# A change to a kernel

A Trainium2 kernel in raw Bass. Each change is traced through the code before it is run; then its result is given, and at the end why.

## The inputs

From the reference program:

~~~python
kernel_name = 'mk_vit_tower_postln_d1_tok_img1024_r4_6b3ebd'
~~~

The reference program's inputs, by name, type and shape:

~~~text
x: float32 [16, 3, 96, 96]
L0_tok_W_lin: float32 [256, 768]
L0_tok_b_lin: float32 [256]
L0_tok_class_token: float32 [1, 1, 256]
L0_tok_position_embeddings: float32 [1, 37, 256]
L0_attn_Wq: float32 [256, 1024]
L0_attn_Wk: float32 [256, 1024]
L0_attn_Wv: float32 [256, 512]
L0_attn_Wa: float32 [256, 8]
L0_attn_Wb: float32 [256, 8]
L0_attn_Wg: float32 [256, 512]
L0_attn_Wo: float32 [512, 256]
L0_attn_A_log: float32 [8]
L0_attn_dt_bias: float32 [8]
L0_attn_conv_q: float32 [1024, 4]
L0_attn_conv_k: float32 [1024, 4]
L0_attn_conv_v: float32 [512, 4]
L0_attn_o_norm_w: float32 [64]
L0_ffn_weight_q: int8 [256, 256]
L0_ffn_weight_scale: float32 [256]
L0_ffn_bias: float32 [256]
~~~

## The kernel

This version passes the check below. Parts that the changes do not touch are left out, as marked.

~~~python
from contextlib import ExitStack
import numpy as np
import concourse.bass as bass
from concourse import mybir
F32 = mybir.dt.float32
BF16 = mybir.dt.bfloat16
I8 = mybir.dt.int8
I32 = mybir.dt.int32
ALU = mybir.AluOpType
ACT = mybir.ActivationFunctionType
AX = mybir.AxisListType
P = 128
NSEQ, T, TP = 16, 37, 40
NT = NSEQ * TP
SPT = 3
TT = SPT * TP
NTILE = -(-NSEQ // SPT)
NTP = NTILE * TT
D = 256
DC = D // P
NF = 6
NPATCH = T - 1
H, KD, VD = 8, 128, 64
NPAIR = H // 2
KS = 4
BL = 10
NB = TP // BL
HSEQ = NSEQ // 2
HTOK = HSEQ * T
HALF = SPT * TT
EPS_NORM2 = 1e-12
EPS_RMS = 1e-5
EPS_LN = 1e-5
EPS_Q = 1e-6
MAGIC = 12582912.0
NR = (BL - 1) * (BL - 1)
TRI = 2 * BL
C_ID = 0
C_IDB = C_ID + P
C_ME = C_IDB + NT
C_MD = C_ME + NT
C_BO = C_MD + NT
C_LOC = C_BO + TT
C_TI = C_LOC + BL
C_END = C_TI + 2 * NTILE * BL
PART = 32
KPART = 2 * PART + H
LN_STEPS = 2 * SPT + 1
Q_STEPS = SPT + 2
def tiles_of(half):
    return [(n, min(TT, NT - n * TT), (n - half * SPT) * TT) for n in range(half * SPT, (half + 1) * SPT)]
ZEROED = 2 + 2 * 5 + 2 + 4 + 4
def first(pair):
    return isinstance(pair, int) and pair == 0
def last(pair):
    return isinstance(pair, int) and pair == NPAIR - 1
def late(pair):
    return isinstance(pair, int) and pair >= NPAIR - 2
def rows_of(n):
    return min(TT, NT - n * TT)
def vit_layer(nc, xT, wlin, wq, wk, wv, wg, wab, wo, pos, vecs, taps, adt, onw, consts, sels, wffn, fvec, out):
    with ExitStack() as ctx:
        def sb(name, shape, dt=F32):
            return ctx.enter_context(nc.sbuf_tensor(name, shape, dt))
        def bank(name, dt=F32):
            return ctx.enter_context(nc.psum_tensor(name, [P, 2048 // mybir.dt.size(dt)], dt))
        def sem(name):
            return ctx.enter_context(nc.semaphore(name))
# ... lines 69 to 101 left out
        XPW = KS - 1 + NT
        xp = [sb(f"xp{c}", [P, XPW]) for c in range(5)]
        conv = [sb(f"conv{c}", [P, NT]) for c in range(5)]
        kqv = [sb(n, [P, NTP]) for n in ("kTa", "kTb", "qTa", "qTb", "vT")]
        kT, qT, vT = kqv[0:2], kqv[2:4], kqv[4]
        qsq = [sb(f"qsq{h}", [P, NTP]) for h in range(2)]
        gates_sb = [sb(f"gate{j}", [TT, NTILE, 2 * VD]) for j in range(2)]
        def gate_of(pair):
            return gates_sb[last(pair)]
        n2 = sb("n2", [TT, 2 * NTILE])
        n2r = sb("n2r", [TT, 2 * NTILE])
        rk2 = sb("rk2", [TT, 2 * NTILE])
        cs = sb("cs", [TT, 2 * NTILE])
        eq = sb("eq", [TT, NPAIR * 2 * NTILE])
        kn = sb("kn", [TT, 2 * NTILE])
# ... lines 117 to 122 left out
        EM = [EMs[:, h, :, :] for h in range(2)]
# ... lines 124 to 130 left out
        T0 = [sb(f"T0{h}", [TT, NTP]) for h in range(2)]
        ZPs = sb("ZPs", [TT, 2, NTILE, 2, TT])
        ZP = [ZPs[:, h, :, :, :] for h in range(2)]
        R = sb("R", [TT, NTILE, 2, VD])
# ... lines 135 to 141 left out
        OT = sb("OT", [P, NPAIR * NTP])
# ... lines 143 to 175 left out
        PA = [bank("PA0"), bank("PA1")]
        PS = [bank("PS0"), bank("PS1")]
        PR = ctx.enter_context(nc.psum_tensor("PR", [P, 2, 512], F32))
        PRF = PR[:, :, :].rearrange("p b n -> p (b n)")
        PQ = NTILE * NR
        PYV = ctx.enter_context(nc.psum_tensor("PYV", [P, 2, 512], F32))
        PY = [PYV[:, 0, :], PYV[:, 1, :]]
# ... lines 183 to 185 left out
        PX = [in_group(PA, n) if n < SPT else in_group((PR[:, 0, :], PR[:, 1, :]), n) for n in range(NTILE)]
        PF = [in_group(PY, n) for n in range(NTILE)]
        PQT = [PS[n // SPT][:, :].bitcast(BF16)[:, (n % SPT) * DC * TT:(n % SPT + 1) * DC * TT]
# ... lines 189 to 217 left out
        r_made = sem("r_made")
        scores_done = sem("scores_done")
        scores_read = sem("scores_read")
# ... lines 221 to 228 left out
        tri_step = sem("tri_step")
        t0_made = sem("t0_made")
        zp_done = sem("zp_done")
        zp_copied = sem("zp_copied")
        solve_done = sem("solve_done")
        y_made = sem("y_made")
        gate_done = sem("gate_done")
        gate_silu = sem("gate_silu")
        osq_done = sem("osq_done")
        o_step = sem("o_step")
        og_made = sem("og_made")
# ... lines 240 to 242 left out
        ot_copied = sem("ot_copied")
        wo_ready = sem("wo_ready")
# ... lines 245 to 287 left out
        def _(gp):
            gp.memset(hT[:, :, :], 0.0).then_inc(zeroed, 1)
            gp.memset(OT[:, :].rearrange("p (k t) -> p k t", t=NTP)[:, :, NT:], 0.0).then_inc(zeroed, 1)
            for c in range(5):
                gp.memset(xp[c][:, :], 0.0).then_inc(zeroed, 1)
                gp.memset(kqv[c][:, NT:], 0.0).then_inc(zeroed, 1)
            for h in range(2):
                gp.memset(qsq[h][:, NT:], 0.0).then_inc(zeroed, 1)
            for h in range(2):
                gp.memset(Xd[h][:, NT:], 0.0).then_inc(zeroed, 1)
                gp.memset(EM[h][:, :, NT:], 0.0).then_inc(zeroed, 1)
            gp.memset(half_c[:, :], 0.5).then_inc(zeroed, 1)
            gp.memset(mhalf_c[:, :], -0.5).then_inc(zeroed, 1)
            gp.memset(ones[:, :], 1.0).then_inc(zeroed, 1)
            gp.memset(parts[:, :], 0.0).then_inc(zeroed, 1)
            gp.wait_ge(cst_loaded, 16)
            gp.wait_ge(zeroed, ZEROED)
            def off_diagonal(h, v):
                gp.wait_ge(scores_read, v * 8 + 2 * h + 2)
                gp.tensor_tensor(EM[h][:, 0, 0:NT], Xf[h][:, :], mask_e, ALU.mult).then_inc(et_made, 1)
            def k_norm(v):
                gp.wait_ge(blk_step, v * 6 + 3)
                gp.tensor_tensor(kn[:, :], n2[:, :], half_c[:, :], ALU.pow).then_inc(kn_made, 1)
            def o_scale(h, u):
                gp.wait_ge(o_step, u * 4 + 2 * h + 2)
                gp.tensor_tensor(onrm[h][:, :], omean[h][:, :], mhalf_c[:, 0:NTILE], ALU.pow).then_inc(onrm_made, 1)
                gp.wait_ge(onrm_made, u * 2 + h + 1)
                gp.wait_ge(og_made, u * 2 + h + 1)
                gp.tensor_tensor(ogn[:, :, h, :], og[h][:, :, :],
                                 onrm[h][:, :].unsqueeze(2).broadcast_to([TT, NTILE, VD]),
                                 ALU.mult).then_inc(ogn_made, 1)
            def body(u, v):
                if v is not None:
                    off_diagonal(0, v)
                    off_diagonal(1, v)
                    k_norm(v)
                if u is not None:
                    o_scale(0, u)
                    o_scale(1, u)
# ... lines 327 to 346 left out
        def _(act):
# ... lines 348 to 360 left out
            def copy_xp(c, half, w):
                act.wait_ge(proj_done, w * 10 + 2 * c + half + 1)
                if not first(w):
                    act.wait_ge(conv_tap[c], w * 3)
                dst = xp[c][:, KS - 1:XPW].rearrange("p (n t) -> p n t", t=TP)
                act.activation(dst[:, half * HSEQ:(half + 1) * HSEQ, 0:T],
                               PA[half][:, 0:HTOK].rearrange("p (n t) -> p n t", t=T),
                               ACT.Copy).then_inc(xp_copied, 1)
            def tap0(c, w):
                act.wait_ge(xp_copied, w * 10 + 2 * c + 2)
                if not first(w):
                    act.wait_ge(silu_done[c], w)
                act.activation(conv[c][:, 0:NT], xp[c][:, 0:NT], ACT.Copy,
                               scale=tap_sb[:, bass.ds(w * (5 * KS) + c * KS, 1)]).then_inc(conv0_made[c], 1)
            def silu(c, w):
                act.wait_ge(conv_tap[c], w * 3 + 3)
                if not first(w):
                    if c < 4:
                        act.wait_ge(scores_done, w * 8 - 2 + 2 * (c % 2))
                    else:
                        act.wait_ge(vtrans_done, w * 2)
                act.activation(kqv[c][:, 0:NT], conv[c][:, 0:NT], ACT.Silu).then_inc(silu_done[c], 1)
            def square_q(h, v):
                act.wait_ge(silu_done[2 + h], v + 1)
                if not first(v):
                    act.wait_ge(qnorm_done, v)
                act.activation(qsq[h][:, 0:NT], qT[h][:, 0:NT], ACT.Square).then_inc(sq_done, 1)
            def gate_half(half, u):
                act.wait_ge(gate_done, u * 2 + half + 1)
                act.activation(gate_of(u)[:, half * SPT:(half + 1) * SPT, :],
                               PA[half][0:TT, 0:SPT * 2 * VD].rearrange("p (n v) -> p n v", v=2 * VD),
                               ACT.Silu).then_inc(gate_silu, 1)
            def copy_zp(h, j, u):
                act.wait_ge(zp_done, u * 6 + 3 * h + j + 1)
                act.activation(ZP[h][:, 2 * j:2 * j + 2, :, :].rearrange("p n m t -> p (n m t)"),
                               PS[(3 * h + j) % 2][0:TT, 0:4 * TT], ACT.Copy).then_inc(zp_copied, 1)
            def square_o(h, u):
                act.wait_ge(solve_done, u * 8 + 6 + h + 1)
                act.activation(osq[h][:, :, :].rearrange("p n v -> p (n v)"), PY[h][0:TT, 0:NTILE * VD],
                               ACT.Square).then_inc(osq_done, 1)
            def copy_ot(half, u):
                act.wait_ge(otrans_done, u * 2 + half + 1)
                n = HALF if half == 0 else NT - HALF
                act.activation(OT[:, bass.ds(u * NTP + half * HALF, n)], (PS if late(u) else PA)[half][:, 0:n],
                               ACT.Copy).then_inc(ot_copied, 1)
            act.wait_ge(small_loaded, 16 * 5)
            act.activation(expA[:, :], adt_sb[:, 0:1], ACT.Exp).then_inc(alpha_act, 1)
# ... lines 408 to 437 left out
            def body(u, v, w):
                U, V, W = u is not None, v is not None, w is not None
                if W: copy_xp(0, 0, w)
                if U: copy_zp(0, 0, u)
                if U: copy_zp(0, 1, u)
                if W: copy_xp(0, 1, w)
                if U: copy_zp(0, 2, u)
                if U: copy_zp(1, 0, u)
                if V: silu(2, v)
                if U: copy_zp(1, 1, u)
                if U: copy_zp(1, 2, u)
                if U and not W: gate_half(0, u)
                if U and not W: gate_half(1, u)
                if V: square_q(0, v)
                if W: tap0(0, w)
                if V: silu(3, v)
                if W: copy_xp(1, 0, w)
                if V: square_q(1, v)
                if W: copy_xp(1, 1, w)
                if V: silu(4, v)
                if W: tap0(1, w)
                if W: copy_xp(2, 0, w)
                if W: copy_xp(2, 1, w)
                if W: tap0(2, w)
                if U and not W: gate_half(0, v)
                if U and not W: gate_half(1, v)
                if U: square_o(0, u)
                if U: square_o(1, u)
                if U and W: gate_half(0, u)
                if U and W: gate_half(1, u)
                if W: silu(0, w)
                if W: copy_xp(3, 0, w)
                if W: copy_xp(3, 1, w)
                if W: tap0(3, w)
                if W: silu(1, w)
                if W: copy_xp(4, 0, w)
                if W: copy_xp(4, 1, w)
                if U: copy_ot(0, u)
                if U: copy_ot(1, u)
                if W: tap0(4, w)
            body(None, 0, 1)
            with act.Fori(0, NPAIR - 2) as p:
                body(p, p + 1, p + 2)
            body(NPAIR - 2, NPAIR - 1, None)
            for h in range(2):
                for j in range(3):
                    copy_zp(h, j, NPAIR - 1)
            square_o(0, NPAIR - 1)
            square_o(1, NPAIR - 1)
            copy_ot(0, NPAIR - 1)
            copy_ot(1, NPAIR - 1)
            def norm1(n):
                act.wait_ge(nm1_made, n // SPT + 1)
                act.activation(h1[:, n, :], PX[n], ACT.Identity, bias=nm1[:, n:n + 1],
                               scale=rs1[:, n:n + 1]).then_inc(h1_made, 1)
            def rounded(n):
                act.wait_ge(q_step, (n // SPT + 1) * Q_STEPS)
                act.activation(hr[:, n, :], h1[:, n, :], ACT.Copy, bias=MAGIC, scale=rqs[:, n:n + 1]).then_inc(hr_made, 1)
            def integers(n):
                act.wait_ge(hr_made, n + 1)
                act.activation(hq[:, n, :], hr[:, n, :], ACT.Copy, bias=-MAGIC).then_inc(hq_made, 1)
            def norm2(n):
                act.wait_ge(nmr_made, n // SPT + 1)
# ... lines 501 to 517 left out
        def _(dve):
# ... lines 519 to 536 left out
            def tap(c, j, w):
                if j == 1:
                    dve.wait_ge(conv0_made[c], w + 1)
                else:
                    dve.wait_ge(conv_tap[c], w * 3 + j - 1)
                dve.scalar_tensor_tensor(conv[c][:, 0:NT], xp[c][:, j:j + NT],
                                         tap_sb[:, bass.ds(w * (5 * KS) + c * KS + j, 1)],
                                         conv[c][:, 0:NT], ALU.mult, ALU.add).then_inc(conv_tap[c], 1)
# ... lines 545 to 578 left out
            def scan(h, v):
                dve.wait_ge(spread_a_done, v * 2 + h + 1)
                if not first(v):
                    dve.wait_ge(scores_read, v * 8)
                dve.tensor_tensor_scan(dec[h][:, :], PRF[0:TT, 0:NT], idb, 0.0,
                                       ALU.mult, ALU.add).then_inc(decay_scanned, 1)
            def a_half(h, half, v):
                n = HALF if half == 0 else NT - HALF
                k = 2 * h + half
                dve.wait_ge(decay_scanned, v * 2 + h + 1)
                dve.wait_ge(scores_done, v * 8 + k + 1)
                dve.tensor_tensor(Xf[h][:, half * HALF:half * HALF + n], PS[k % 2][0:TT, 0:n],
                                  dec[h][:, half * HALF:half * HALF + n], ALU.mult).then_inc(scores_read, 1)
            def own_block(h, v):
                dve.wait_ge(scores_read, v * 8 + 2 * h + 2)
                dve.tensor_tensor(Xd[h][:, 0:NT], Xf[h][:, :], mask_d, ALU.mult).then_inc(xd_made, 1)
            def gather(h, v):
                dve.wait_ge(xd_made, v * 2 + h + 1)
                dve.tensor_reduce(xg[:, h, :, :], Xd[h][:, :].rearrange("p (n b m) -> p n m b", b=SPT * NB, m=BL),
                                  AX.X, ALU.add).then_inc(xg_made, 1)
            def m_half(h, half, v):
                n = HALF if half == 0 else NT - HALF
                k = 4 + 2 * h + half
                dve.wait_ge(scores_done, v * 8 + k + 1)
                dve.tensor_tensor(EM[h][:, 1, half * HALF:half * HALF + n], PS[k % 2][0:TT, 0:n],
                                  dec[h][:, half * HALF:half * HALF + n], ALU.mult).then_inc(scores_read, 1)
            def block_scales(v):
                b = v * 6
                dve.wait_ge(xg_made, v * 2 + 2)
                dve.tensor_tensor(xgd[:, :, :], xg[:, :, :, :].rearrange("p h n m -> p (h n) m"),
                                  place.unsqueeze(1).broadcast_to([TT, 2 * NTILE, BL]), ALU.mult).then_inc(blk_step, 1)
                dve.wait_ge(blk_step, b + 1)
                dve.tensor_reduce(n2r[:, :], xgd[:, :, :], AX.X, ALU.add).then_inc(blk_step, 1)
                dve.wait_ge(blk_step, b + 2)
                dve.tensor_scalar(n2[:, :], n2r[:, :], EPS_NORM2, None, ALU.max).then_inc(blk_step, 1)
                dve.wait_ge(blk_step, b + 3)
                dve.reciprocal(rk2[:, :], n2[:, :]).then_inc(blk_step, 1)
                dve.wait_ge(blk_step, b + 4)
                dve.tensor_tensor(cs[:, :].rearrange("p (h n) -> p h n", h=2), rk2[:, :].rearrange("p (h n) -> p h n", h=2),
                                  beta[:, :, bass.ds(v * 2, 2)].rearrange("p n h -> p h n"), ALU.mult).then_inc(blk_step, 1)
                dve.wait_ge(blk_step, b + 5)
                dve.tensor_tensor(xgc[:, :, :, :].rearrange("p h n m -> p (h n) m"),
                                  xg[:, :, :, :].rearrange("p h n m -> p (h n) m"),
                                  cs[:, :].unsqueeze(2).broadcast_to([TT, 2 * NTILE, BL]), ALU.mult).then_inc(blk_step, 1)
            def q_norm(v):
                dve.wait_ge(qnorm_done, v + 1)
                dve.tensor_scalar(eq[:, bass.ds(v * (2 * NTILE), 2 * NTILE)], PR[0:TT, 1, PQ:PQ + 2 * NTILE],
                                  EPS_NORM2, EPS_RMS, ALU.max, ALU.mult).then_inc(eq_made, 1)
            def spread(h, v):
                dve.wait_ge(blk_step, v * 6 + 6)
                dve.tensor_tensor(spr[h][:, :].rearrange("p (n m u) -> p n m u", m=BL - 1, u=BL - 1),
                                  xgc[:, h, :, 1:BL].unsqueeze(3).broadcast_to([TT, NTILE, BL - 1, BL - 1]),
                                  place[:, 0:BL - 1].unsqueeze(1).unsqueeze(1).broadcast_to([TT, NTILE, BL - 1, BL - 1]),
                                  ALU.mult).then_inc(spread_made, 1)
            def sub_start(v):
                if not first(v):
                    dve.wait_ge(t0_made, v * 2)
                dve.tensor_copy(tri[:, :, :, :].rearrange("p h n u -> p (h n u)"), tri_init).then_inc(tri_step, 1)
            def sub_product(m, v):
                entries = PR[0:TT, :, 0:NTILE * NR].rearrange("p h (n m u) -> p h n m u", m=BL - 1, u=BL - 1)[:, :, :, m - 1, 0:m]
                dve.wait_ge(rep_done, v * 2 + 2)
                dve.wait_ge(tri_step, v * TRI + 2 * (BL - m) - 1)
                dve.tensor_tensor(tmp[:, :, :, 0:m], entries, tri[:, :, :, m:m + 1].broadcast_to([TT, 2, NTILE, m]),
                                  ALU.mult).then_inc(tri_step, 1)
            def sub_difference(m, v):
                dve.wait_ge(tri_step, v * TRI + 2 * (BL - m))
                dve.tensor_tensor(tri[:, :, :, 0:m], tri[:, :, :, 0:m], tmp[:, :, :, 0:m], ALU.subtract).then_inc(tri_step, 1)
            def sub_end(v):
                dve.wait_ge(tri_step, v * TRI + TRI - 1)
                dve.tensor_tensor(tric[:, :, :, :].rearrange("p h n u -> p (h n) u"),
                                  tri[:, :, :, :].rearrange("p h n u -> p (h n) u"),
                                  cs[:, :].unsqueeze(2).broadcast_to([TT, 2 * NTILE, BL]), ALU.mult).then_inc(tri_step, 1)
            def expand(h, v):
                if h == 0:
                    dve.wait_ge(tri_step, v * TRI + TRI)
                dve.tensor_tensor(T0[h][:, :].rearrange("p (n b u) -> p n b u", b=SPT * NB, u=BL),
                                  tric[:, h, :, :].unsqueeze(2).broadcast_to([TT, NTILE, SPT * NB, BL]),
                                  block_ones.rearrange("p (b u) -> p b u", u=BL).unsqueeze(1).broadcast_to(
                                      [TT, NTILE, SPT * NB, BL]), ALU.mult).then_inc(t0_made, 1)
            def rhs(half, v):
                if half == 0:
                    dve.wait_ge(kn_made, v + 1)
                    if not first(v):
                        dve.wait_ge(y_made, v * 6)
                dve.wait_ge(vtrans_done, v * 2 + half + 1)
                for h in range(2):
                    src = PA[half][0:TT, 0:SPT * 2 * VD].rearrange("p (n h v) -> p n h v", h=2, v=VD)[:, :, h, :]
                    dve.tensor_tensor(R[:, half * SPT:(half + 1) * SPT, h, :], src,
                                      kn[:, h * NTILE + half * SPT:h * NTILE + (half + 1) * SPT].unsqueeze(2)
                                      .broadcast_to([TT, SPT, VD]), ALU.mult).then_inc(r_made, 1)
            def y_round(h, j, u):
                dve.wait_ge(solve_done, u * 8 + 2 * j + h + 1)
                dve.tensor_tensor(y[h][:, :, :], R[:, :, h, :],
                                  PY[h][0:TT, 0:NTILE * VD].rearrange("p (n v) -> p n v", v=VD),
                                  ALU.subtract).then_inc(y_made, 1)
            def o_gate(h, u):
                dve.wait_ge(osq_done, u * 2 + h + 1)
                dve.wait_ge(gate_silu, u * 2 + 2)
                dve.tensor_tensor(og[h][:, :, :], PY[h][0:TT, 0:NTILE * VD].rearrange("p (n v) -> p n v", v=VD),
                                  gate_of(u)[:, :, h * VD:(h + 1) * VD], ALU.mult).then_inc(og_made, 1)
            def o_norm(h, u):
                dve.wait_ge(osq_done, u * 2 + h + 1)
                dve.tensor_reduce(osum[h][:, :], osq[h][:, :, :], AX.X, ALU.add).then_inc(o_step, 1)
                dve.wait_ge(o_step, u * 4 + 2 * h + 1)
                dve.scalar_tensor_tensor(omean[h][:, :], osum[h][:, :], 1.0 / VD,
                                         eq[:, bass.ds(u * (2 * NTILE) + h * NTILE, NTILE)],
                                         ALU.mult, ALU.add).then_inc(o_step, 1)
            dve.wait_ge(cst_loaded, 16)
            def body(u, v, w):
                U, V, W = u is not None, v is not None, w is not None
                if V: scan(0, v)
                if V: tap(3, 1, v)
                if V: scan(1, v)
                if V: tap(4, 1, v)
                if V: tap(3, 2, v)
                if V: tap(4, 2, v)
                if V: tap(3, 3, v)
                if U: y_round(0, 0, u)
                if V: tap(4, 3, v)
                if V: a_half(0, 0, v)
                if V: a_half(0, 1, v)
                if U: y_round(1, 0, u)
                if V: own_block(0, v)
                if V: a_half(1, 0, v)
                if V: a_half(1, 1, v)
                if U: y_round(0, 1, u)
                if V: gather(0, v)
                if V: own_block(1, v)
                if U: y_round(1, 1, u)
                if V: m_half(0, 0, v)
                if V: m_half(0, 1, v)
                if V: gather(1, v)
                if U: y_round(0, 2, u)
                if V: block_scales(v)
                if U: y_round(1, 2, u)
                if V: m_half(1, 0, v)
                if V: spread(0, v)
                if V: q_norm(v)
                if V: spread(1, v)
                if V: m_half(1, 1, v)
                if V: rhs(0, v)
                if V: rhs(1, v)
                if V: sub_start(v)
                if W: taps(0, w)
                for m in range(BL - 1, 0, -1):
                    if V: sub_product(m, v)
                    if W and m % 3 == 0: tap(1, 4 - m // 3, w)
                    if V: sub_difference(m, v)
                    if U and m == 8: o_norm(0, u)
                    if U and m == 7: o_norm(1, u)
                    if U and m == 6: o_gate(0, u)
                    if U and m == 5: o_gate(1, u)
                if V: sub_end(v)
                if W: tap(2, 1, w)
                if V: expand(0, v)
                if W: tap(2, 2, w)
                if V: expand(1, v)
                if W: tap(2, 3, w)
            body(None, 0, 1)
            with dve.Fori(0, NPAIR - 2) as p:
                body(p, p + 1, p + 2)
            dve.wait_ge(tail_loaded, 16 * 4)
            dve.tensor_scalar(wo_sb[:, :, :], wo_sb[:, :, :], onw_sb[:, 0:1], None, ALU.mult).then_inc(wo_ready, 1)
            dve.tensor_copy(wf[:, :, :].rearrange("p c n -> p (c n)"), wf8[:, :].bitcast(I8)).then_inc(wo_ready, 1)
            dve.tensor_copy(idb16[:, :], ident).then_inc(wo_ready, 1)
            body(NPAIR - 2, NPAIR - 1, None)
            for j in range(NB - 1):
                y_round(0, j, NPAIR - 1)
                y_round(1, j, NPAIR - 1)
            for h in range(2):
                o_norm(h, NPAIR - 1)
                o_gate(h, NPAIR - 1)
            def group(g):
                return range(g * SPT, (g + 1) * SPT)
            def bank_full(n):
                return n + 2 if n % SPT == 0 else n + 1
            def moments(g, norm, step):
                st, mv = ((st1, mv1), (st2, mv2))[norm]
# ... lines 757 to 760 left out
                dve.tensor_scalar(ve[:, norm, g * SPT:(g + 1) * SPT], mv[:, g * SPT:(g + 1) * SPT, 1],
                                  EPS_LN, None, ALU.add).then_inc(step, 1)
            def stats(g):
                for n in group(g):
# ... lines 765 to 813 left out
        def _(pe):
            for j in range(NF):
                pe.wait_ge(patch_loaded[j], 32)
                for m in range(DC):
                    for half in range(2):
                        n = HSEQ * NPATCH
                        mm = pe.matmul((PA, PS)[m][half][:, 0:n], wlin_sb[:, j, m * P:(m + 1) * P],
                                       x_sb[:, j, half * n:(half + 1) * n], start=(j == 0), stop=(j == NF - 1))
            mm.then_inc(patch_done, 1)
            w_of = ((wk_sb, 0), (wk_sb, 1), (wq_sb, 0), (wq_sb, 1), (wv_sb, 0))
            landed = (wk_loaded, wk_loaded, wq_loaded, wq_loaded, wv_loaded)
            read = [None, None]
            def take(half, sem, value):
                if read[half] is not None:
                    pe.wait_ge(*read[half])
                read[half] = (sem, value)
            def project(c, half, w):
                if half == 0:
                    pe.wait_ge(landed[c], w * 16 + 16)
                wt, h = w_of[c]
                take(half, xp_copied, w * 10 + 2 * c + half + 1)
                for k in range(DC):
                    mm = pe.matmul(PA[half][:, 0:HTOK], wt[:, k, h * KD:(h + 1) * KD],
                                   hT[:, k, 0:NT].rearrange("p (n t) -> p n t", t=TP)[:, half * HSEQ:(half + 1) * HSEQ, 0:T],
                                   start=(k == 0), stop=(k == DC - 1))
                mm.then_inc(proj_done, 1)
            def gates(half, u):
                take(half, gate_silu, u * 2 + half + 1)
                for i, (n, _, _) in enumerate(tiles_of(half)):
                    for k in range(DC):
                        mm = pe.matmul(PA[half][0:TT, i * 2 * VD:(i + 1) * 2 * VD], hT[:, k, n * TT:(n + 1) * TT],
                                       wg_sb[:, bass.ds((u * DC + k) * (2 * VD), 2 * VD)], start=(k == 0), stop=(k == DC - 1))
                mm.then_inc(gate_done, 1)
            pe.wait_ge(small_loaded, 16 * 5)
            pe.wait_ge(h_step, 9)
            project(0, 0, 0)
            project(0, 1, 0)
            for j in range(2):
                for c in range(DC):
                    mm = pe.matmul(PY[j][0:H, 0:NT // 2], wab_sb[:, c, 0:H], hT[:, c, j * NT // 2:(j + 1) * NT // 2],
                                   start=(c == 0), stop=(c == DC - 1))
                mm.then_inc(alphaz_done, 1)
            for n in range(NTILE):
                for c in range(DC):
                    mm = pe.matmul(PRF[0:TT, n * H:(n + 1) * H], hT[:, c, n * TT:(n + 1) * TT], wab_sb[:, c, H:2 * H],
                                   start=(c == 0), stop=(c == DC - 1))
            mm.then_inc(beta_done, 1)
            for c in range(1, 5):
                project(c, 0, 0)
# ... lines 863 to 867 left out
            def spread_alpha(h, v):
                if h == 0:
                    if not first(v):
                        pe.wait_ge(tri_step, v * TRI)
                else:
                    pe.wait_ge(decay_scanned, v * 2 + 1)
                for a, b in ((0, 512), (512, NT)):
                    mm = pe.matmul(PRF[0:TT, a:b], sel[:, bass.ds((v * 2 + h) * TT, TT)], parts[:, a:b], start=True, stop=True)
                mm.then_inc(spread_a_done, 1)
            def q_norm(v):
                pe.wait_ge(sq_done, v * 2 + 2)
                pe.wait_ge(decay_scanned, v * 2 + 2)
                for h in range(2):
                    for n in range(NTILE):
                        k = PQ + h * NTILE + n
                        mm = pe.matmul(PR[0:TT, 1, k:k + 1], qsq[h][:, n * TT:(n + 1) * TT], ones[:, :], start=True, stop=True)
                mm.then_inc(qnorm_done, 1)
            def v_trans(half, v):
                pe.wait_ge(silu_done[4], v + 1)
                take(half, r_made, v * 4 + 2 * half + 2)
                for i, (n, _, _) in enumerate(tiles_of(half)):
                    mm = pe.transpose(PA[half][0:TT, i * P:(i + 1) * P], vT[:, n * TT:(n + 1) * TT], ident)
                mm.then_inc(vtrans_done, 1)
            def scores(k, v, u):
                q, h, half = k // 4, (k // 2) % 2, k % 2
                if k >= 2:
                    pe.wait_ge(scores_read, v * 8 + k - 1)
                elif u is not None:
                    pe.wait_ge(zp_copied, u * 6 + 5 + k)
                if half == 0:
                    pe.wait_ge(silu_done[2 * q + h], v + 1)
                    if q:
                        pe.wait_ge(silu_done[h], v + 1)
                for n, cols, off in tiles_of(half):
                    mm = pe.matmul(PS[k % 2][0:TT, off:off + cols], kT[h][:, n * TT:(n + 1) * TT],
                                   (kT, qT)[q][h][:, n * TT:n * TT + cols], start=True, stop=True)
                mm.then_inc(scores_done, 1)
            def replicate(h, v):
                pe.wait_ge(spread_made, v * 2 + h + 1)
                if h == 1:
                    pe.wait_ge(eq_made, v + 1)
                pe.matmul(PR[0:TT, h, 0:NTILE * NR], block_ones, spr[h][:, :], start=True, stop=True).then_inc(rep_done, 1)
            def zp(h, j, u):
                i = 3 * h + j
                if j == 0:
                    pe.wait_ge(t0_made, u * 2 + h + 1)
                    pe.wait_ge(et_made, u * 2 + h + 1)
                if i < 2:
                    pe.wait_ge(scores_read, u * 8 + 8)
                    if last(u):
                        pe.wait_ge(ot_copied, u * 2)
                else:
                    pe.wait_ge(zp_copied, u * 6 + i - 1)
                for n in (2 * j, 2 * j + 1):
                    mm = pe.matmul(PS[i % 2][0:TT, (n % 2) * 2 * TT:(n % 2 + 1) * 2 * TT], T0[h][:, n * TT:(n + 1) * TT],
                                   EM[h][:, :, n * TT:(n + 1) * TT], start=True, stop=True)
                mm.then_inc(zp_done, 1)
            def solve(h, j, u):
                if j == 0:
                    pe.wait_ge(zp_copied, u * 6 + 3 * h + 3)
                    pe.wait_ge(r_made, u * 4 + 4)
                else:
                    pe.wait_ge(y_made, u * 6 + 2 * (j - 1) + h + 1)
                for n in range(NTILE):
                    mm = pe.matmul(PY[h][0:TT, n * VD:(n + 1) * VD], ZP[h][:, n, 1 if j == NB - 1 else 0, :],
                                   y[h][:, n, :] if j else R[:, n, h, :], start=True, stop=True)
                mm.then_inc(solve_done, 1)
            def o_trans(half, u):
                pe.wait_ge(ogn_made, u * 2 + 2)
                if late(u):
                    if last(u):
                        pe.wait_ge(zp_copied, u * 6 + 6)
                    else:
                        pe.wait_ge(scores_read, (u + 2) * 8)
                else:
                    take(half, ot_copied, u * 2 + half + 1)
                for n, cols, off in tiles_of(half):
                    mm = pe.transpose((PS if late(u) else PA)[half][:, off:off + cols],
                                      ogn[0:cols, n, :, :].rearrange("p h v -> p (h v)"), cst[0:cols, C_ID:C_ID + cols])
                mm.then_inc(otrans_done, 1)
            def attn_out(n, pairs):
                if 0 in pairs:
                    for c in range(DC):
                        pe.matmul(PX[n][:, c * P:(c + 1) * P], hT[:, c, n * TT:(n + 1) * TT], ident,
                                  start=(c == 0 and n % SPT % 2 == 0), stop=False)
                for k in pairs:
                    mm = pe.matmul(PX[n], OT[:, k * NTP + n * TT:k * NTP + (n + 1) * TT], wo_sb[:, k, :],
                                   start=False, stop=(k == NPAIR - 1 and n % SPT != 0))
                return mm
            def early_out():
                pe.wait_ge(wo_ready, 3)
                pe.wait_ge(gate_silu, 2 * NPAIR)
                for n in range(SPT):
                    attn_out(n, range(NPAIR - 2))
            def body(u, v, w):
                U, V, W = u is not None, v is not None, w is not None
                if V: spread_alpha(0, v)
                if W: project(0, 0, w)
                if U: zp(0, 0, u)
                if V: spread_alpha(1, v)
                if U: zp(0, 1, u)
                if W: project(0, 1, w)
                if U: zp(0, 2, u)
                if U: zp(1, 0, u)
                if U: solve(0, 0, u)
                if U: zp(1, 1, u)
                if U: zp(1, 2, u)
                if U and not W: gates(0, u)
                if U and not W: gates(1, u)
                if W: project(1, 0, w)
                if V: scores(0, v, u)
                if V: scores(1, v, u)
                if U: solve(1, 0, u)
                if V: scores(2, v, u)
                if U: solve(0, 1, u)
                if V: scores(3, v, u)
                if W: project(1, 1, w)
                if U: solve(1, 1, u)
                if V: scores(4, v, u)
                if V: scores(5, v, u)
                if W: project(2, 0, w)
                if U: solve(0, 2, u)
                if V: scores(6, v, u)
                if W: project(2, 1, w)
                if U: solve(1, 2, u)
                if V: q_norm(v)
                if V: scores(7, v, u)
                if V: v_trans(0, v)
                if V: v_trans(1, v)
                if V: replicate(0, v)
                if V: replicate(1, v)
                if U: solve(0, 3, u)
                if U: solve(1, 3, u)
                if U and W: gates(0, u)
                if U and W: gates(1, u)
                if U and not W: gates(0, v)
                if U and not W: gates(1, v)
                if U and not W: early_out()
                if W: project(3, 0, w)
                if W: project(3, 1, w)
                if W: project(4, 0, w)
                if W: project(4, 1, w)
                if U: o_trans(0, u)
                if U: o_trans(1, u)
            body(None, 0, 1)
            with pe.Fori(0, NPAIR - 2) as p:
                read[:] = [(conv0_made[4], p + 2), (conv0_made[4], p + 2)]
                body(p, p + 1, p + 2)
            read[:] = [(conv0_made[4], NPAIR), (conv0_made[4], NPAIR)]
            body(NPAIR - 2, NPAIR - 1, None)
            u = NPAIR - 1
            zp(0, 0, u)
            zp(0, 1, u)
            pe.wait_ge(ot_copied, 2 * u)
            for n in range(SPT):
                attn_out(n, (u - 1,))
            zp(0, 2, u)
            zp(1, 0, u)
            solve(0, 0, u)
            zp(1, 1, u)
            zp(1, 2, u)
            attn_out(SPT, range(u))
            for j in range(NB - 1):
                solve(1, j, u)
                solve(0, j + 1, u)
            solve(1, NB - 1, u)
            for n in range(SPT + 1, NTILE):
                attn_out(n, range(u))
            o_trans(0, u)
            o_trans(1, u)
            for n in range(NTILE):
                pe.wait_ge(ot_copied, 2 * u + n // SPT + 1)
                attn_out(n, (u,)).then_inc(x1_done, 1)
            def q_trans(n):
                pe.wait_ge(hq_made, n + 1)
                for c in range(DC):
                    mm = pe.transpose(PQT[n][:, c, :], hq[:, n, c * P:(c + 1) * P], idb16[0:TT, 0:TT])
                mm.then_inc(qT_done, 1)
            def ffn(n):
                pe.wait_ge(hqT_made, n + 1)
                if n >= SPT:
                    pe.wait_ge(ffn_step, SPT)
                for c in range(DC):
                    mm = pe.matmul(PF[n], hqT[:, n, c, :], wf[:, c, :], start=(c == 0), stop=(c == DC - 1))
                mm.then_inc(ffn_done, 1)
            for g in range(2):
                for n in range(g * SPT, (g + 1) * SPT):
# ... lines 1055 to 1057 left out
def constants():
# ... lines 1059 to 1063 left out
    c[0:TT, C_IDB:C_IDB + NT] = np.tile(np.eye(TT), (1, NTILE))[:, 0:NT]
    c[0:TT, C_ME:C_ME + NT] = np.tile(~own, (1, NTILE))[:, 0:NT]
    c[0:TT, C_MD:C_MD + NT] = np.tile(own, (1, NTILE))[:, 0:NT]
    c[0:TT, C_BO:C_BO + TT] = own
    c[0:TT, C_LOC:C_LOC + BL] = loc[:, None] == np.arange(BL)[None]
    c[0:TT, C_TI:C_TI + 2 * NTILE * BL] = np.tile(loc[:, None] == np.arange(BL)[None], (1, 2 * NTILE))
# ... lines 1070 to 1075 left out
def by_pair(w, width):
    return w.reshape(DC, P, NPAIR, width).transpose(2, 1, 0, 3)
def kernel(**inputs):
# ... lines 1079 to 1105 left out
    args = [nc.dram_tensor(k, v.shape, mybir.dt.from_np(v.dtype), kind="ExternalInput").ap() for k, v in arrays.items()]
    out = nc.dram_tensor("out_slots", (NT, D), F32, kind="ExternalOutput").ap()
# ... lines 1108 to 1111 left out
~~~

## The check

Each version is built for the chip and then run in the instruction-level simulator with its race detector on. The run must end, and the outputs must be finite and agree with the reference within bounds. A version can fail by a data race, a semaphore race, a deadlock, NaN or inf, wrong values, a read of memory that it has not written, or a refusal by the build. The simulator fills memory that was never written with NaN and refuses most reads of bytes that still belong to an earlier tile. The race detector takes semaphore waits and drains, with what follows from them, as order. Queue order serves between TensorE's matmuls and transposes, except in the row-tile case below; on another engine it does not order a compute instruction's write after an earlier compute instruction's read, whatever the distance. It also counts as data races, when nothing orders them, two engines on one PSUM bank and 32-partition quadrant, reads included; two matmuls from different row tiles of one tiling mode into one bank and quadrant; and two Pool instructions in which different Q7 cores both read or both write the same 16 partitions, the cores being counted from each operand's start partition. A wait on an engine's compute instruction covers its earlier compute instructions. Most reads of SBUF or PSUM bytes last written under another tensor's name are refused, padding included.

## Change 1, to the kernel above

~~~diff
--- before.py
+++ after.py
@@ -54,8 +54,12 @@
     return isinstance(pair, int) and pair == 0
 def last(pair):
     return isinstance(pair, int) and pair == NPAIR - 1
+def beside_last(pair):
+    return isinstance(pair, int) and pair == NPAIR - 2
 def late(pair):
     return isinstance(pair, int) and pair >= NPAIR - 2
+def gate_count(pair, half):
+    return (0 if last(pair) else 2 * pair + 2) + half + 1
 def rows_of(n):
     return min(TT, NT - n * TT)
 def vit_layer(nc, xT, wlin, wq, wk, wv, wg, wab, wo, pos, vecs, taps, adt, onw, consts, sels, wffn, fvec, out):
@@ -105,9 +109,9 @@
         kqv = [sb(n, [P, NTP]) for n in ("kTa", "kTb", "qTa", "qTb", "vT")]
         kT, qT, vT = kqv[0:2], kqv[2:4], kqv[4]
         qsq = [sb(f"qsq{h}", [P, NTP]) for h in range(2)]
-        gates_sb = [sb(f"gate{j}", [TT, NTILE, 2 * VD]) for j in range(2)]
-        def gate_of(pair):
-            return gates_sb[last(pair)]
+        gate = sb("gate", [TT, NPAIR * NTILE, 2 * VD])
+        def gate_of(pair, tile, count):
+            return gate[:, bass.ds(pair * NTILE + tile, count), :]
         n2 = sb("n2", [TT, 2 * NTILE])
         n2r = sb("n2r", [TT, 2 * NTILE])
         rk2 = sb("rk2", [TT, 2 * NTILE])
@@ -304,6 +308,8 @@
             gp.wait_ge(zeroed, ZEROED)
             def off_diagonal(h, v):
                 gp.wait_ge(scores_read, v * 8 + 2 * h + 2)
+                if not first(v):
+                    gp.wait_ge(zp_done, v * 6 - 3 + 3 * h)
                 gp.tensor_tensor(EM[h][:, 0, 0:NT], Xf[h][:, :], mask_e, ALU.mult).then_inc(et_made, 1)
             def k_norm(v):
                 gp.wait_ge(blk_step, v * 6 + 3)
@@ -386,14 +392,14 @@
                     act.wait_ge(qnorm_done, v)
                 act.activation(qsq[h][:, 0:NT], qT[h][:, 0:NT], ACT.Square).then_inc(sq_done, 1)
             def gate_half(half, u):
-                act.wait_ge(gate_done, u * 2 + half + 1)
-                act.activation(gate_of(u)[:, half * SPT:(half + 1) * SPT, :],
+                act.wait_ge(gate_done, gate_count(u, half))
+                act.activation(gate_of(u, half * SPT, SPT),
                                PA[half][0:TT, 0:SPT * 2 * VD].rearrange("p (n v) -> p n v", v=2 * VD),
                                ACT.Silu).then_inc(gate_silu, 1)
             def copy_zp(h, j, u):
                 act.wait_ge(zp_done, u * 6 + 3 * h + j + 1)
                 act.activation(ZP[h][:, 2 * j:2 * j + 2, :, :].rearrange("p n m t -> p (n m t)"),
-                               PS[(3 * h + j) % 2][0:TT, 0:4 * TT], ACT.Copy).then_inc(zp_copied, 1)
+                               (PA if beside_last(u) else PS)[(3 * h + j) % 2][0:TT, 0:4 * TT], ACT.Copy).then_inc(zp_copied, 1)
             def square_o(h, u):
                 act.wait_ge(solve_done, u * 8 + 6 + h + 1)
                 act.activation(osq[h][:, :, :].rearrange("p n v -> p (n v)"), PY[h][0:TT, 0:NTILE * VD],
@@ -446,11 +452,11 @@
                 if V: silu(2, v)
                 if U: copy_zp(1, 1, u)
                 if U: copy_zp(1, 2, u)
-                if U and not W: gate_half(0, u)
-                if U and not W: gate_half(1, u)
                 if V: square_q(0, v)
                 if W: tap0(0, w)
                 if V: silu(3, v)
+                if not U: gate_half(0, NPAIR - 1)
+                if not U: gate_half(1, NPAIR - 1)
                 if W: copy_xp(1, 0, w)
                 if V: square_q(1, v)
                 if W: copy_xp(1, 1, w)
@@ -459,13 +465,11 @@
                 if W: copy_xp(2, 0, w)
                 if W: copy_xp(2, 1, w)
                 if W: tap0(2, w)
-                if U and not W: gate_half(0, v)
-                if U and not W: gate_half(1, v)
                 if U: square_o(0, u)
                 if U: square_o(1, u)
-                if U and W: gate_half(0, u)
-                if U and W: gate_half(1, u)
                 if W: silu(0, w)
+                if W: gate_half(0, v)
+                if W: gate_half(1, v)
                 if W: copy_xp(3, 0, w)
                 if W: copy_xp(3, 1, w)
                 if W: tap0(3, w)
@@ -478,14 +482,29 @@
             body(None, 0, 1)
             with act.Fori(0, NPAIR - 2) as p:
                 body(p, p + 1, p + 2)
-            body(NPAIR - 2, NPAIR - 1, None)
+            u, v = NPAIR - 2, NPAIR - 1
+            silu(2, v)
+            copy_zp(0, 0, u)
+            copy_zp(0, 1, u)
+            silu(3, v)
+            copy_zp(0, 2, u)
+            copy_zp(1, 0, u)
+            square_q(0, v)
+            copy_zp(1, 1, u)
+            square_q(1, v)
+            copy_zp(1, 2, u)
+            silu(4, v)
+            square_o(0, u)
+            square_o(1, u)
             for h in range(2):
                 for j in range(3):
-                    copy_zp(h, j, NPAIR - 1)
-            square_o(0, NPAIR - 1)
-            square_o(1, NPAIR - 1)
-            copy_ot(0, NPAIR - 1)
-            copy_ot(1, NPAIR - 1)
+                    copy_zp(h, j, v)
+            copy_ot(0, u)
+            copy_ot(1, u)
+            for h in range(2):
+                square_o(h, v)
+            for half in range(2):
+                copy_ot(half, v)
             def norm1(n):
                 act.wait_ge(nm1_made, n // SPT + 1)
                 act.activation(h1[:, n, :], PX[n], ACT.Identity, bias=nm1[:, n:n + 1],
@@ -599,6 +618,8 @@
             def m_half(h, half, v):
                 n = HALF if half == 0 else NT - HALF
                 k = 4 + 2 * h + half
+                if not first(v):
+                    dve.wait_ge(zp_done, v * 6 - 3 + 3 * h)
                 dve.wait_ge(scores_done, v * 8 + k + 1)
                 dve.tensor_tensor(EM[h][:, 1, half * HALF:half * HALF + n], PS[k % 2][0:TT, 0:n],
                                   dec[h][:, half * HALF:half * HALF + n], ALU.mult).then_inc(scores_read, 1)
@@ -673,9 +694,9 @@
                                   ALU.subtract).then_inc(y_made, 1)
             def o_gate(h, u):
                 dve.wait_ge(osq_done, u * 2 + h + 1)
-                dve.wait_ge(gate_silu, u * 2 + 2)
+                dve.wait_ge(gate_silu, gate_count(u, 1))
                 dve.tensor_tensor(og[h][:, :, :], PY[h][0:TT, 0:NTILE * VD].rearrange("p (n v) -> p n v", v=VD),
-                                  gate_of(u)[:, :, h * VD:(h + 1) * VD], ALU.mult).then_inc(og_made, 1)
+                                  gate_of(u, 0, NTILE)[:, :, h * VD:(h + 1) * VD], ALU.mult).then_inc(og_made, 1)
             def o_norm(h, u):
                 dve.wait_ge(osq_done, u * 2 + h + 1)
                 dve.tensor_reduce(osum[h][:, :], osq[h][:, :, :], AX.X, ALU.add).then_inc(o_step, 1)
@@ -741,13 +762,57 @@
             dve.tensor_scalar(wo_sb[:, :, :], wo_sb[:, :, :], onw_sb[:, 0:1], None, ALU.mult).then_inc(wo_ready, 1)
             dve.tensor_copy(wf[:, :, :].rearrange("p c n -> p (c n)"), wf8[:, :].bitcast(I8)).then_inc(wo_ready, 1)
             dve.tensor_copy(idb16[:, :], ident).then_inc(wo_ready, 1)
-            body(NPAIR - 2, NPAIR - 1, None)
+            u, v = NPAIR - 2, NPAIR - 1
+            scan(0, v)
+            tap(3, 1, v)
+            a_half(0, 0, v)
+            a_half(0, 1, v)
+            scan(1, v)
+            tap(3, 2, v)
+            own_block(0, v)
+            a_half(1, 0, v)
+            a_half(1, 1, v)
+            tap(3, 3, v)
+            own_block(1, v)
+            gather(0, v)
+            tap(4, 1, v)
+            y_round(0, 0, u)
+            gather(1, v)
+            m_half(0, 0, v)
+            m_half(0, 1, v)
+            block_scales(v)
+            y_round(1, 0, u)
+            spread(0, v)
+            y_round(0, 1, u)
+            tap(4, 2, v)
+            q_norm(v)
+            spread(1, v)
+            m_half(1, 0, v)
+            m_half(1, 1, v)
+            tap(4, 3, v)
+            y_round(1, 1, u)
+            sub_start(v)
+            y_round(0, 2, u)
+            sub_product(BL - 1, v)
+            sub_difference(BL - 1, v)
+            y_round(1, 2, u)
+            rhs(0, v)
+            rhs(1, v)
+            for m in range(BL - 2, 0, -1):
+                sub_product(m, v)
+                sub_difference(m, v)
+            sub_end(v)
+            expand(0, v)
+            expand(1, v)
+            for h in range(2):
+                o_norm(h, u)
+                o_gate(h, u)
             for j in range(NB - 1):
-                y_round(0, j, NPAIR - 1)
-                y_round(1, j, NPAIR - 1)
+                y_round(0, j, v)
+                y_round(1, j, v)
             for h in range(2):
-                o_norm(h, NPAIR - 1)
-                o_gate(h, NPAIR - 1)
+                o_norm(h, v)
+                o_gate(h, v)
             def group(g):
                 return range(g * SPT, (g + 1) * SPT)
             def bank_full(n):
@@ -838,7 +903,7 @@
                                    start=(k == 0), stop=(k == DC - 1))
                 mm.then_inc(proj_done, 1)
             def gates(half, u):
-                take(half, gate_silu, u * 2 + half + 1)
+                take(half, gate_silu, gate_count(u, half))
                 for i, (n, _, _) in enumerate(tiles_of(half)):
                     for k in range(DC):
                         mm = pe.matmul(PA[half][0:TT, i * 2 * VD:(i + 1) * 2 * VD], hT[:, k, n * TT:(n + 1) * TT],
@@ -892,6 +957,8 @@
                 q, h, half = k // 4, (k // 2) % 2, k % 2
                 if k >= 2:
                     pe.wait_ge(scores_read, v * 8 + k - 1)
+                elif beside_last(u):
+                    pe.wait_ge(scores_read, v * 8)
                 elif u is not None:
                     pe.wait_ge(zp_copied, u * 6 + 5 + k)
                 if half == 0:
@@ -912,14 +979,14 @@
                 if j == 0:
                     pe.wait_ge(t0_made, u * 2 + h + 1)
                     pe.wait_ge(et_made, u * 2 + h + 1)
-                if i < 2:
+                if beside_last(u):
+                    take(i % 2, zp_copied, u * 6 + i + 1)
+                elif i < 2:
                     pe.wait_ge(scores_read, u * 8 + 8)
-                    if last(u):
-                        pe.wait_ge(ot_copied, u * 2)
                 else:
                     pe.wait_ge(zp_copied, u * 6 + i - 1)
                 for n in (2 * j, 2 * j + 1):
-                    mm = pe.matmul(PS[i % 2][0:TT, (n % 2) * 2 * TT:(n % 2 + 1) * 2 * TT], T0[h][:, n * TT:(n + 1) * TT],
+                    mm = pe.matmul((PA if beside_last(u) else PS)[i % 2][0:TT, (n % 2) * 2 * TT:(n % 2 + 1) * 2 * TT], T0[h][:, n * TT:(n + 1) * TT],
                                    EM[h][:, :, n * TT:(n + 1) * TT], start=True, stop=True)
                 mm.then_inc(zp_done, 1)
             def solve(h, j, u):
@@ -935,10 +1002,9 @@
             def o_trans(half, u):
                 pe.wait_ge(ogn_made, u * 2 + 2)
                 if late(u):
+                    pe.wait_ge(zp_copied, NPAIR * 6)
                     if last(u):
-                        pe.wait_ge(zp_copied, u * 6 + 6)
-                    else:
-                        pe.wait_ge(scores_read, (u + 2) * 8)
+                        pe.wait_ge(ot_copied, u * 2)
                 else:
                     take(half, ot_copied, u * 2 + half + 1)
                 for n, cols, off in tiles_of(half):
@@ -954,11 +1020,6 @@
                     mm = pe.matmul(PX[n], OT[:, k * NTP + n * TT:k * NTP + (n + 1) * TT], wo_sb[:, k, :],
                                    start=False, stop=(k == NPAIR - 1 and n % SPT != 0))
                 return mm
-            def early_out():
-                pe.wait_ge(wo_ready, 3)
-                pe.wait_ge(gate_silu, 2 * NPAIR)
-                for n in range(SPT):
-                    attn_out(n, range(NPAIR - 2))
             def body(u, v, w):
                 U, V, W = u is not None, v is not None, w is not None
                 if V: spread_alpha(0, v)
@@ -972,8 +1033,8 @@
                 if U: solve(0, 0, u)
                 if U: zp(1, 1, u)
                 if U: zp(1, 2, u)
-                if U and not W: gates(0, u)
-                if U and not W: gates(1, u)
+                if not U: gates(0, NPAIR - 1)
+                if not U: gates(1, NPAIR - 1)
                 if W: project(1, 0, w)
                 if V: scores(0, v, u)
                 if V: scores(1, v, u)
@@ -998,11 +1059,8 @@
                 if V: replicate(1, v)
                 if U: solve(0, 3, u)
                 if U: solve(1, 3, u)
-                if U and W: gates(0, u)
-                if U and W: gates(1, u)
-                if U and not W: gates(0, v)
-                if U and not W: gates(1, v)
-                if U and not W: early_out()
+                gates(0, v)
+                gates(1, v)
                 if W: project(3, 0, w)
                 if W: project(3, 1, w)
                 if W: project(4, 0, w)
@@ -1014,25 +1072,64 @@
                 read[:] = [(conv0_made[4], p + 2), (conv0_made[4], p + 2)]
                 body(p, p + 1, p + 2)
             read[:] = [(conv0_made[4], NPAIR), (conv0_made[4], NPAIR)]
-            body(NPAIR - 2, NPAIR - 1, None)
-            u = NPAIR - 1
+            u, v = NPAIR - 2, NPAIR - 1
+            spread_alpha(0, v)
+            scores(0, v, u)
+            scores(1, v, u)
+            spread_alpha(1, v)
             zp(0, 0, u)
+            scores(2, v, u)
             zp(0, 1, u)
-            pe.wait_ge(ot_copied, 2 * u)
-            for n in range(SPT):
-                attn_out(n, (u - 1,))
+            scores(3, v, u)
             zp(0, 2, u)
             zp(1, 0, u)
+            scores(4, v, u)
             solve(0, 0, u)
+            scores(5, v, u)
             zp(1, 1, u)
             zp(1, 2, u)
+            solve(0, 1, u)
+            solve(1, 0, u)
+            q_norm(v)
+            scores(6, v, u)
+            scores(7, v, u)
+            solve(1, 1, u)
+            replicate(0, v)
+            replicate(1, v)
+            solve(0, 2, u)
+            v_trans(0, v)
+            v_trans(1, v)
+            solve(1, 2, u)
+            solve(0, NB - 1, u)
+            solve(1, NB - 1, u)
+            pe.wait_ge(wo_ready, 3)
+            pe.wait_ge(r_made, v * 4 + 4)
+            for n in range(SPT):
+                attn_out(n, range(u))
+            zp(0, 0, v)
+            zp(0, 1, v)
+            pe.wait_ge(tri_step, (v + 1) * TRI)
             attn_out(SPT, range(u))
-            for j in range(NB - 1):
-                solve(1, j, u)
-                solve(0, j + 1, u)
-            solve(1, NB - 1, u)
-            for n in range(SPT + 1, NTILE):
-                attn_out(n, range(u))
+            zp(0, 2, v)
+            zp(1, 0, v)
+            solve(0, 0, v)
+            zp(1, 1, v)
+            zp(1, 2, v)
+            attn_out(SPT + 1, range(u))
+            solve(1, 0, v)
+            solve(0, 1, v)
+            o_trans(0, u)
+            o_trans(1, u)
+            solve(1, 1, v)
+            solve(0, 2, v)
+            solve(1, 2, v)
+            solve(0, 3, v)
+            solve(1, 3, v)
+            attn_out(SPT + 2, range(u))
+            pe.wait_ge(ot_copied, 2 * v)
+            for n in range(NTILE):
+                attn_out(n, (u,))
+            u = v
             o_trans(0, u)
             o_trans(1, u)
             for n in range(NTILE):
~~~

### Trace

1. Hunks in order.
 - Helpers: `beside_last` (pair 2) and `gate_count` are added.
 - SBUF: `gates_sb` (two tensors) becomes `gate`, with one region per pair.
 - Pool: `off_diagonal` gains a `zp_done` wait.
 - ACT: `gate_half` uses new counts and a new destination. `copy_zp` reads PA for pair 2. Body gate placement moves, and the tail is written out by hand.
 - DVE: `m_half` gains a `zp_done` wait, `o_gate` uses new counts, and the tail is written out.
 - PE: `gates`, `scores`, `zp` and `o_trans` waits change. `early_out` goes, body gates move, and the tail is reordered over PA, PS, PR, PY.

2. Gate counts. NPAIR is 4. The prologue issues `gates(0..1, NPAIR - 1)`, with counts 1, 2. Then `gates(.., v)` gives 3, 4 for pair 0. Trip p=0 gives 5, 6 for pair 1, and p=1 gives 7, 8 for pair 2. ACT issues `gate_half` in the same order: pair 3, pair 0, then v. `o_gate` waits for 4, 6, 8 and 2. `last(p)` on a loop register is False, so the formula yields 2·pair+2. All counts agree.

3. Does the prologue hang on the early gates? ACT reaches `gate_half(0, 3)` after `silu(3, 0)`, which needs `tap(3, 3, 0)`. DVE does that before any `a_half`. PE issues the gates before `project(1, 0, 1)`. No cycle there. In the later group, `gate_half(0, v)` follows `silu(0, w)`, whose taps come after `rhs` on DVE and do not need `project(3, ..)`. Whether `wg_sb` is awaited before the first gates lies in left-out lines.

4. New `zp_done` waits: at v=1 the values are 3 (h=0) and 6 (h=1), which is all three `zp` of that h for pair 0. At v=3 they are 15 and 18. PE issues `zp(0, 2, u)` before `scores(4, v, u)`, and `zp(1, 2, u)` before `scores(6, ..)`, so `m_half` can be reached. EM is ordered after its readers.

5. PE tail: `scores(0, v, u)` and `scores(1, v, u)` now come before `zp(.., u)`. Is `Xf` safe from `off_diagonal(0, 2)` when `a_half(0, 0, 3)` writes it? DVE passed `dve.wait_ge(kn_made, v + 1)` in `rhs(0, 2)`, and `k_norm` follows both `off_diagonal` calls on Pool. That wait covers them.

6. `zp` for pair 2 in PA: i=0 and i=1 wait on `conv0_made[4]` ≥ 4, which ACT increments after `copy_ot` of pair 1 and the last `copy_xp`. i=2 waits for `zp_copied` 13, i=3 for 14, i=4 for 15, i=5 for 16. ACT copies in that order from the same bank. PS for `scores(0, 3)` waits `scores_read` ≥ 24. Both hold.

7. Does the numbering of `solve_done` survive the reordering? `y_round(h, j, u)` waits for `u * 8 + 2 * j + h + 1`, so the required PE order is (0,0), (1,0), (0,1), (1,1), and so on. The new tail for u=2 issues:
 - `solve(0, 0, u)` → 17
 - `solve(0, 1, u)` → 18
 - `solve(1, 0, u)` → 19
 - `solve(1, 1, u)` → 20

 `solve(0, 1, u)` itself waits only `y_made` ≥ 13, which is `y_round(0, 0, 2)`.
 `y_round(1, 0, 2)` waits `solve_done` ≥ 18. That is met by `solve(0, 1, 2)`, which wrote PY[0]. The instruction reads PY[1], which `solve(1, 0, 2)` writes afterwards.

8. Could another wait on DVE cover `solve(1, 0, 2)`? Before `y_round(1, 0, u)` DVE does `gather(1, v)`, `m_half(0, 0, v)`, `m_half(0, 1, v)` and `block_scales(v)`. Their largest PE wait is `scores_done` ≥ 30, that is `scores(5, 3)`, issued before `zp(1, 1, u)`. `zp_done` ≥ 15 is earlier still. Nothing reaches past `solve(1, 0, 2)`. In the other direction, `solve(1, 0, 2)` has j=0 and waits `zp_copied` ≥ 18 and `r_made` ≥ 12, neither of which follows `y_round(1, 0, 2)`. So a PE write and a DVE read of PY[1], partitions 0 to 119, are unordered. The Trainium skill's PSUM page also says two engines on one bank and quadrant must be kept apart by semaphores. This is a data race on every schedule.

9. Does anything hang before that? `y_round(1, 0, u)` is released by 18, so DVE goes on. `q_norm(3)` needs `sq_done` 8; ACT does `square_q(1, v)` after `copy_zp(1, 1, u)`, whose `zp` precedes it on PE. `v_trans` needs `silu(4, v)`, whose last tap on DVE needs `scores(7)`, already issued. `solve(1, 2, u)` needs `y_made` 16, before `rhs`. No cycle appears.

10. Pair 3 solves: (0,0), (1,0), (0,1), (1,1), (0,2), (1,2), (0,3), (1,3). The numbering is right. But what protects PY[0] from `solve(0, 0, v)`? `o_gate(0, u)` of pair 2 reads PY[0] and now comes on DVE after `expand(1, v)`. `solve(0, 0, v)` waits for `zp_copied` 21 and `r_made` 16, and the preceding `zp(1, 0, v)` for `t0_made` 8, which is `expand(1, v)` itself. None comes after `o_gate(0, u)`. ACT's `square_o(0, u)` is covered, since it precedes `copy_zp(.., v)`, but DVE's read is not. In the loop body `o_gate` came before `expand`, so `t0_made` covered it. This is a second unordered pair.

11. Ranking. The counts, the PA use and the new waits hold. The first fault met is `y_round(1, 0, 2)` against `solve(1, 0, 2)` on PY[1], independent of timing. The `o_gate(0, 2)` / `solve(0, 0, 3)` pair on PY[0] follows. Stale values would also result, but the race detector should report first. `solve_done` is raised by PE alone in order, so it is no semaphore race. The forecast is a data race.

Verdict before the run: it fails with a data race (chance of passing: 3 in 100).

### Result

The version failed with a data race.

~~~text
PsumBankConflict: PSUM bank conflict (core 0): DVE READ(PYV) and the earlier PE WRITE(PYV) both use PSUM bank 7, partitions 0-31, and nothing orders them: the earlier instruction is PE instruction #496 and engine DVE is only synchronized with PE instructions through #490.
Prior Instruction I-2243 :  PE Matmult out=[dt.float32@PYV_set+832:[[1024, 120], [1, 64]]] in=[dt.float32@R_set+704:[[768, 120], [1, 64]], dt.float32@ZPs_set+2640:[[2880, 120], [1, 120]]] start_tensor_calc=True stop_tensor_calc=True tile_size=(128, 128) tile_position=(0, 0)  update:S[solve_done]++1
Current Instruction I-1361 : DVE TensorTensor wait:S[solve_done]>=18 out=[dt.float32@y1_set:[[384, 120], [1, 384]]] in=[dt.float32@R_set+64:[[768, 120], [128, 6], [1, 64]], dt.float32@PYV_set+512:[[1024, 120], [1, 384]]] op=AluOpType.subtract  update:S[y_made]++1
~~~

## Trying a fix

Steps 7 and 8 found it: `solve_done` ≥ 18 is met by `solve(0, 1, u)`, while PE #496, writing PYV bank 7, is `solve(1, 0, u)`. The issue order must match the numbering. Step 10's `o_gate` slip needs `og_made` 6 before the last pair's solves.

~~~diff
--- before.py
+++ after.py
@@ -1089,6 +1089,6 @@
             zp(1, 1, u)
             zp(1, 2, u)
+            solve(1, 0, u)
             solve(0, 1, u)
-            solve(1, 0, u)
             q_norm(v)
             scores(6, v, u)
@@ -1113,4 +1113,5 @@
             zp(0, 2, v)
             zp(1, 0, v)
+            pe.wait_ge(og_made, 2 * v)
             solve(0, 0, v)
             zp(1, 1, v)
~~~

With the swap, count 18 is `solve(1, 0, 2)` and 19 is `solve(0, 1, 2)`, as `y_round` expects. The wait for `og_made` 6 puts both PY banks' reads by `o_gate` before pair 3 overwrites them. It should not hang: `o_gate(1, 2)` needs only `osq_done` 6, from solves already issued. The remaining risk is a further hazard in the rewritten tail or in left-out lines. Chance of passing: 88 in 100.

The patched version passed the check.

The run confirms that the two hunks together pass; neither was tested alone, and the patched version was not run on a chip. By the code the swap cures the fault and keeps the change. The forecast's "needs only `osq_done` 6" is incomplete: `o_gate(1, 2)` also waits for `gate_silu` 8. One wait for 6 holds `solve(0, 0, v)` for PY[1]'s read too; by the code 5 there and 6 before `solve(1, 0, v)` would order both reads as well.

## Why change 1 failed

A counting semaphore raised by one engine's compute instructions alone, in order, as `solve_done` is by PE, names an instruction only by its place in issue order, as `y_round`'s wait formula shows. Before the change, `body` issued `solve(1, 0, u)` before `solve(0, 1, u)`. A chip could be harmed too, depending on timing: the wait admits a read before its data exist, and the Trainium skill's PSUM page says a TensorE write against a VectorE read in one bank and quadrant at the same time raises an error.

The trace in hindsight. The forecast was right, and by the real cause. Step 7 decided it by numbering the solves, and step 8 by excluding other cover. Step 10's second race is real in the code, but no run reported it; the patched version orders that pair with `og_made` ≥ 6. Step 3 left the `wg_sb` load to left-out lines; the pass of the patched version speaks for it. Step 11's "Stale values would also result" says too much: that depends on timing, and the message names the PE write as the earlier of the two instructions.

To carry over. When a shared-counter producer sequence is reordered by hand, recount which instruction each consumer's wait value now names. When reads of a buffer move later on their engine, check which wait of the next writer still covers them.
